# A change to a kernel

A Trainium2 kernel in raw Bass. Each change is traced through the code before it is run; then its result is given, and at the end why.

## The inputs

The reference program's inputs, by name, type and shape:

~~~text
x: float32 [16, 224, 512]
ctx_768: float32 [16, 750, 384]
L0_xattn_Wq: float32 [512, 512]
L0_xattn_bq: float32 [512]
L0_xattn_Wk: float32 [512, 384]
L0_xattn_bk: float32 [512]
L0_xattn_Wv: float32 [512, 384]
L0_xattn_bv: float32 [512]
L0_xattn_Wo: float32 [512, 512]
L0_xattn_bo: float32 [512]
L0_ffn_w1: float32 [8, 512, 256]
L0_ffn_b1: float32 [8, 256]
L0_ffn_w2: float32 [8, 256, 512]
L0_ffn_b2: float32 [8, 512]
L0_ffn_centroids: float32 [8, 512]
L0_ffn_w_route: float32 [8, 512]
~~~

## The kernel

This version passes the check below. Parts that the changes do not touch are left out, as marked.

~~~python
from contextlib import ExitStack
import concourse.bass as bass
from concourse import mybir
F32 = mybir.dt.float32
F32R = mybir.dt.float32r
ALU = mybir.AluOpType
ACT = mybir.ActivationFunctionType
AX = mybir.AxisListType
P = 128
B, NQ, D = 16, 224, 512
NKV, C = 750, 384
H, HD = 16, 32
SCALE = 1.0 / float(HD) ** 0.5
EPS = 1e-5
DC, CC = D // P, C // P
QT, QP = 2, NQ // 2
KT, KP = 6, NKV // 6
GH = 4
NG = H // GH
NCH = KT // 2
HALF = ((0, 376), (374, 376))
KHALF = ((0, 376), (376, 374))
ONES_ROW = 96
I32 = mybir.dt.int32
RSQRT_SEED = float(0x5F3759DF)
RSQRT_STEPS = 12
SCRATCH = {}
def rsqrt(dve, done, before, src, eps, guard, v, y, tmp, first=0, last=RSQRT_STEPS):
# ... lines 29 to 42 left out
def wait_all(eng, *waits):
    counts = [n if isinstance(n, int) else eng.snap(eng.to_reg(n)) for _, n in waits]
    for (semaphore, _), n in zip(waits, counts):
        eng.wait_ge(semaphore, n)
GROUPS = B * NG
SB, MB = 2, 3
OS = 5
XU = GH * NQ // P
LAST = 5
LN_STEPS, Y_STEPS, LATE_STEPS = 8, 16, 2 * RSQRT_STEPS + 3
LATE = B - 1
E, DE = 8, 256
TT = B * QT
NORM_EPS2 = 1e-24
FT = E * DE // P
TB = 512
NB = B * NQ // TB
TILES = (2 * B * NQ + E * (P - 1)) // P
LC = TILES + 1
DUMP = B * NQ
W_PIECES = 2 * E
ACT_EARLY = E + 3
XG, YO = 6, 4
CHUNK = 8
CHUNKS = TT // CHUNK
ROWS = 3 * CHUNK
WIDE = D + 4
MASKED = -1e30
GAP_STEP = 8
C_LOADS = 5
# ... lines 73 to 91 left out
UNITS = misc_units()
def attention_phase(nc, *args):
    SCRATCH["attention"] = args
def expert_phase(nc, x1_d, w1, b1, w2, b2, centroids, w_route, ident_d, gates_dram, out):
    x, ctxT, wqT, bq, wkT, bk, wvT, bv, woT, bo, ident, x1 = SCRATCH["attention"]
    with ExitStack() as es:
        start = -(-nc.sbuf_base // 32) * 32
        es.enter_context(nc.sbuf_tensor("arena", [P, (nc.sbuf_top - start) // 4 - 8], F32))
        def region(at):
            here = [at]
            def take(name, shape, dt=F32):
                offset, size = here[0], 4
                for n in shape[1:]:
                    size *= n
                here[0] += -(-size // 32) * 32
                return nc.alloc_sbuf_tensor_at(name, shape, dt, offset=offset)
            return take, here
        def sem(name):
            return es.enter_context(nc.semaphore(name))
        rows = nc.dram_tensor("rows_d", (2 * DUMP + YO, WIDE), F32, kind="Internal").ap()
        sb, here = region(start)
# ... lines 113 to 131 left out
        zone_c = here[0]
# ... lines 133 to 138 left out
        o_s = sb("o_s", [P, NQ])
        rw = sb("rw", [P, DC, 2 * E])
        mneg = sb("mneg", [XU, P], F32R)
        here[0] = zone_end = max(here[0], zone_c + 4 * (E * D + ROWS * P + TT * LC))
        bq_s, bk_s, bv_s = sb("bq_s", [P, NG]), sb("bk_s", [P, NG]), sb("bv_s", [P, NG])
        id_s = sb("id_s", [P, P])
        lgs = sb("lgs", [P, TT, E])
# ... lines 146 to 154 left out
        in_a, end_a = region(start)
        w1_h, w1_l = in_a("w1_h", [P, E, DC, DE], F32R), in_a("w1_l", [P, E, DC, DE], F32R)
        b1_hl, ones_r = in_a("b1_hl", [P, E, DE], F32R), in_a("ones_r", [P, P], F32R)
        b1_s, lane = in_a("b1_s", [P, 2 * E]), in_a("lane", [P, 1])
        iota, token = in_a("iota", [P, P]), in_a("token", [P, TT])
        assert end_a[0] <= last_at
        table_t, table_x = in_a("table_t", [P, LC], I32), in_a("table_x", [P, LC], I32)
        which, which_i = in_a("which", [1, LC]), in_a("which_i", [1, LC], I32)
        count, tiles_f = in_a("count", [P, E], I32), in_a("tiles_f", [P, E])
        ends, bases = in_a("ends", [P, E]), in_a("bases", [P, E])
        need = in_a("need", [1, YO, LC], I32)
        low, high = in_a("low", [P, 2, TT]), in_a("high", [P, 2, TT])
        empty, slot_f, later = in_a("empty", [P, LC]), in_a("slot_f", [P, LC]), in_a("later", [P, LC])
        assert end_a[0] <= zone_b
        in_b, end_b = region(zone_b)
# ... lines 170 to 177 left out
        in_t, end_t = region(after_w2)
        zero, gate4 = in_t("zero", [YO, WIDE]), in_t("gate4", [P, TT, 2, 4])
        first_of_at = end_t[0]
        first_of, cand = in_t("first_of", [P, TT, E]), in_t("cand", [P, TT, E])
        most_at = end_t[0]
        most, runner, best, gap = (in_t(name, [P, TT]) for name in ("most", "runner", "best", "gap"))
        picks, upper, all_one = in_t("picks", [P, 2, TT, E], F32R), in_t("upper", [P, P], F32R), in_t("all_one", [P, P], F32R)
        going = in_t("going", [P, E, 2 * TT])
        totals_at = end_t[0]
        total = in_t("total", [P, E, 2 * TT])
        run, prod, slot = in_t("run", [P, E, 2 * TT]), in_t("prod", [P, E, 2 * TT]), in_t("slot", [P, 2 * TT, E])
        after_totals = end_t[0]
        spot, spot_i, low_i = in_t("spot", [P, 2, TT]), in_t("spot_i", [P, 2, TT], I32), in_t("low_i", [P, 2, TT], I32)
        hot_tok1 = in_t("hot_tok1", [P, TT, LC], F32R)
        assert end_t[0] <= zone_c
        in_e, end_e = region(totals_at)
        hot_eq = in_e("hot_eq", [P, TT, LC])
        assert end_e[0] <= after_totals
        in_p, end_p = region(first_of_at)
        past, landed = in_p("past", [1, LC, E - 1]), in_p("landed", [1, LC])
# ... lines 198 to 202 left out
        y_out = in_c("y_out", [P, YO, D])
        assert end_c[0] <= zone_end
        in_h, end_h = region(xTs_at)
        hot_row, hot_tok0 = in_h("hot_row", [P, ROWS, P], F32R), in_h("hot_tok0", [P, TT, LC], F32R)
        hot_tok = (hot_tok0, hot_tok1)
        assert end_h[0] <= zone_end
        S = es.enter_context(nc.psum_tensor("S", [P, SB, 512], F32))
        X = es.enter_context(nc.psum_tensor("X", [P, 2, 512], F32))
        O = es.enter_context(nc.psum_tensor("O", [P, 512], F32))
        M = es.enter_context(nc.psum_tensor("M", [P, MB, 512], F32))
# ... lines 213 to 224 left out
        bo_added = sem("bo_added")
# ... lines 226 to 240 left out
        made, zeroed, masks = sem("made"), sem("zeroed"), sem("masks")
# ... lines 242 to 246 left out
        place, sums_full = sem("place"), sem("sums_full")
        col_done, row_done, hot_used = sem("col_done"), sem("row_done"), sem("hot_used")
        table_step, table_done, which_done = sem("table_step"), sem("table_done"), sem("which_done")
# ... lines 250 to 265 left out
        def v_of(g):
            t, par = g % NG, g // NG % 2
            if t < 2:
                return v01[:, :, P * t:P * (t + 1)]
            return v23[:, par, :, P * (t - 2):P * (t - 1)]
        def bank_of(kind, n):
            return M[:, UNITS[kind, n][0], :]
        def wait_full(eng, kind, n):
            bank, count = UNITS[kind, n]
            eng.wait_ge(misc_full[bank], count + 1)
        def wait_free(eng, kind, n):
            bank, count = UNITS[kind, n]
            eng.wait_ge(misc_free[bank], count + 1)
        def freed(kind, n):
            return misc_free[UNITS[kind, n][0]]
        def residual_of(b):
            return x_ln if b == B - 1 else x_res
        def roots(b):
            return Y_STEPS * min(b, LATE) + LATE_STEPS * max(0, b - LATE)
        def shifted(b):
            return roots(b) + (LN_STEPS if b < LATE else RSQRT_STEPS + 1)
        def split3(pe, out, lhs, rhs, first, last):
            pe.matmul(out, lhs[0], rhs[0], start=first, stop=False)
            pe.matmul(out, lhs[0], rhs[1], start=False, stop=False)
            return pe.matmul(out, lhs[1], rhs[0], start=False, stop=last)
# ... lines 291 to 293 left out
        XT, HP, Y = S, X, M[:, 0:2, :]
        def ht(i):
            return M[:, 2, :] if i % 2 else O
        with nc.Block() as block:
            @block.sync
            def _(sp):
                def load_w(n, dst, src):
                    sp.dma_start(dst.rearrange("p (c n) -> p c n", n=D),
                                 src.rearrange("(c p) n -> p c n", p=P)).then_inc(w_in[n], 16)
                def load_ctx(b, c):
                    if b:
                        sp.wait_ge(ctx_lo, CC * (b - 1) + c + 1)
                    sp.dma_start(ctx_r[:, c, :], ctxv[b, c]).then_inc(ctx_in[c], 16)
                def load_x(b):
                    if b:
                        wait_full(sp, "xT1", b - 1)
                    sp.dma_start(x_ln[0:QP, :, :], xv[b]).then_inc(x_in, 16)
# ... lines 311 to 319 left out
                def store_x1(b):
                    for qt in range(QT):
                        wait_free(sp, f"O{qt}", b)
                    sp.dma_start(x1v[b], residual_of(b)[0:QP, :, :]).then_inc(x1_out, 16)
                def store_xn(b):
                    sp.wait_ge(yn_done, QT * (b + 1))
                    for i in range(2):
                        sp.dma_start(xnv[b, i], x_res[0:QP, :, :]).then_inc(xn_out, 16)
# ... lines 328 to 346 left out
                def put_max(g):
                    wait_free(sp, "mT", g)
                    sp.dma_start(qst[ONES_ROW:ONES_ROW + 1, g % 2, :, :].bitcast(F32),
                                 mneg[:, :].bitcast(F32)).then_inc(m_in, 16)
# ... lines 351 to 363 left out
                def load_pieces(first, last):
                    for n in range(first, last):
                        src, _, lo = pieces[n]
                        sp.dma_start(lo.bitcast(F32), src).then_inc(ew_in[n], 16)
# ... lines 368 to 417 left out
            def _(pool):
                def ctx_lo_part(b, c):
                    pool.wait_ge(ctx_hi, CC * b + c + 1)
                    if b:
                        wait_full(pool, "V5", b - 1)
                    pool.tensor_tensor(out=ctx_l[:, c, :], in0=ctx_r[:, c, :], in1=ctx_h[:, c, :],
                                       op=ALU.subtract).then_inc(ctx_lo, 1)
                def add_step(g, i):
                    if not 0 <= g < GROUPS or (g == GROUPS - 1 and i >= 3):
                        return
                    p, half = (i + 1) // 2, (i + 1) % 2
                    total = psum_p[0:KP, g % 2, :, :]
                    tiles = [pr[0:KP, (3 * g + p) % 2, :, h, :] for h in range(2)]
                    pool.wait_ge(exp_done, 12 * g + 4 * p + 4)
                    if i == 0:
                        if g >= 2:
                            wait_full(pool, "den", g - 2)
                        pool.tensor_tensor(out=total, in0=tiles[0], in1=tiles[1], op=ALU.add).then_inc(sum_step, 1)
                    else:
                        pool.wait_ge(sum_step, 5 * g + i)
                        pool.tensor_tensor(out=total, in0=total, in1=tiles[half], op=ALU.add).then_inc(sum_step, 1)
                def ctx_low(b):
                    if b < B:
                        for c in range(CC):
                            ctx_lo_part(b, c)
# ... lines 443 to 522 left out
                def constants():
                    wait_full(pool, "K1", GROUPS - 1)
                    pool.iota(iota[:, :], [[1, P]], base=0, channel_multiplier=0,
                              allow_small_or_imprecise_dtypes=True).then_inc(made, 1)
                    pool.iota(lane[:, :], [[1, 1]], base=DUMP + 1, channel_multiplier=1,
                              allow_small_or_imprecise_dtypes=True).then_inc(made, 1)
                    pool.iota(token[:, :], [[QP, TT]], base=1, channel_multiplier=1,
                              allow_small_or_imprecise_dtypes=True).then_inc(made, 1)
                    pool.memset(ones_r[:, :].bitcast(F32), 1.0).then_inc(made, 1)
                    pool.memset(b1_hl[:, :, :].bitcast(F32), 0.0).then_inc(zeroed, 1)
                def after(g):
                    if g == GROUPS - 3:
                        add_bo(B - 1)
                    if g != GROUPS:
                        return
                    constants()
                    pool.wait_ge(pv_done, 3 * GROUPS)
                    wait_full(pool, "den", GROUPS - 1)
                    pool.memset(zero[:, :], 0.0).then_inc(zeroed, 1)
                    pool.memset(gate4[:, :, :, :], 0.0).then_inc(zeroed, 1)
                    pool.iota(first_of[:, :, :], [[0, TT], [-1, E]], base=E, channel_multiplier=0,
                              allow_small_or_imprecise_dtypes=True).then_inc(made, 1)
                    pool.memset(all_one[:, :].bitcast(F32), 1.0).then_inc(made, 1)
                    pool.memset(going[:, :, :], 1.0).then_inc(made, 1)
                    pool.wait_ge(made, 7)
                    pool.memset(going[:, :, 0:1], 0.0).then_inc(made, 1)
                def first(g, b):
                    add_step(g - 1, 3)
                    add_step(g - 1, 4)
                    ln_rsqrt(b + 1)
                    add_step(g, 0)
                    add_step(g, 1)
                    add_step(g, 2)
                    if b < B:
                        add_bo(b - 1)
# ... lines 558 to 564 left out
                def third(g, b):
                    add_step(g - 1, 3)
                    add_step(g - 1, 4)
                    add_step(g, 0)
                    add_step(g, 1)
                    add_step(g, 2)
# ... lines 571 to 612 left out
                def w_split(dst, raw, scale, n):
                    act.wait_ge(w_in[n], 16)
                    act.activation(dst[:, :, :], raw.rearrange("p (c n) -> p c n", n=D), ACT.Copy,
                                   scale=scale).then_inc(w_hi, 1)
                def ctx_hi_part(b, c):
                    act.wait_ge(ctx_in[c], 16 * (b + 1))
                    if b and c == 0:
                        wait_full(act, "K1", NG * b - 1)
                        wait_full(act, "V5", b - 1)
                    act.activation(ctx_h[:, c, :], ctx_r[:, c, :], ACT.Copy).then_inc(ctx_hi, 1)
                def ctx_high(b):
                    if b < B:
                        for c in range(CC):
                            ctx_hi_part(b, c)
# ... lines 627 to 753 left out
                def w_part(n):
                    src, hi, lo = pieces[n]
                    act.wait_ge(ew_in[n], 16)
                    act.activation(hi, lo.bitcast(F32), ACT.Copy).then_inc(ew_hi, 1)
                def after(g):
                    if g == GROUPS - 1:
                        act.wait_ge(b1_full, 1)
                        act.wait_ge(x_full, XU * GROUPS)
                        act.activation(b1_th[:, :], HP[0:2 * E, 0, 0:P], ACT.Copy).then_inc(b1_hi, 1)
                    if g == GROUPS:
                        act.wait_ge(kst_in[1], 48 * (GROUPS // 2))
                        act.wait_ge(qst_in[1], 48 * (GROUPS // 2))
                        act.wait_ge(pv_done, 3 * GROUPS)
                        wait_full(act, "den", GROUPS - 1)
                        act.wait_ge(b1_both, 32)
                        for n in range(ACT_EARLY):
                            w_part(n)
                    if g == GROUPS + NG - 1:
                        for n in range(ACT_EARLY, W_PIECES):
                            w_part(n)
                def first(g, b):
                    q_hi(g + 2)
                    q_apart(g + 2)
                    o_copy(g - 1)
                    exps(g, 0)
                    k_hi(g + 2, 0)
                    exps(g, 1)
                    exps(g, 2)
                    k_hi(g + 2, 1)
                    exps(g, 3)
                    v_out(b, 4)
                    o_hi(g - 1)
                    exps(g, 4)
                    exps(g, 5)
                    v_out(b, 5)
                    exps(g, 6)
                    exps(g, 7)
                    ln_apply(b + 1)
                    exps(g, 8)
                    exps(g, 9)
                    exps(g, 10)
                    exps(g, 11)
                    max_out(g + 1)
# ... lines 797 to 871 left out
                def x_high(i):
                    act.wait_ge(t_full, i + 1)
                    if i >= 2:
                        act.wait_ge(h_full, i - 1)
                    act.activation(xTs[:, 0, i % 2, :, :], XT[:, i % 2, :].rearrange("p (c n) -> p c n", n=P),
                                   ACT.Copy).then_inc(xh_done, 1)
                def gelu(i):
                    act.wait_ge(h_full, i + 1)
                    if i >= 2:
                        act.wait_ge(ht_full, i - 1)
                    act.activation(hid[:, i % 2, :], HP[:, i % 2, 0:DE], ACT.Gelu).then_inc(gelu_done, 1)
# ... lines 883 to 907 left out
            def _(dve):
                def w_rest(dst, hi, raw, scale, n):
                    dve.wait_ge(w_hi, n + 1)
                    dve.scalar_tensor_tensor(out=dst[:, :, :], in0=raw.rearrange("p (c n) -> p c n", n=D),
                                             scalar=scale, in1=hi[:, :, :], op0=ALU.mult,
                                             op1=ALU.subtract).then_inc(w_lo, 1)
# ... lines 914 to 1038 left out
                def w_part(n):
                    src, hi, lo = pieces[n]
                    dve.wait_ge(ew_hi, n + 1)
                    dve.tensor_tensor(out=lo, in0=lo.bitcast(F32), in1=hi, op=ALU.subtract).then_inc(ew_lo, 1)
                def after(g):
                    if g == GROUPS - 1:
                        dve.wait_ge(b1_hi, 1)
                        dve.tensor_tensor(out=b1_tl[:, :], in0=HP[0:2 * E, 0, 0:P], in1=b1_th[:, :],
                                          op=ALU.subtract).then_inc(b1_lo, 1)
                    if g == GROUPS:
                        for n in range(6):
                            w_part(n)
                    if g == GROUPS + 2:
                        dve.wait_ge(made, 8)
                        dve.tensor_scalar(upper[:, :], iota[:, :], float(DUMP + 1), lane[:, 0:1], ALU.add,
                                          ALU.is_gt).then_inc(masks, 1)
                        for n in range(6, 10):
                            w_part(n)
                def first(g, b):
                    maximum(g + 1, 0)
                    q_lo(g + 2)
                    maximum(g + 1, 1)
                    maximum(g + 1, 2)
                    k_lo(g + 2, 0)
                    maximum(g + 1, 3)
                    k_lo(g + 2, 1)
                    invert(g - 1)
                    normalise(g - 1)
                    maximum(g + 1, 4)
                    o_lo(g - 1)
                    maximum(g + 1, 5)
                    maximum(g + 1, 6)
                    keep_logits(b - 2, 0)
                    keep_logits(b - 2, 1)
# ... lines 1073 to 1123 left out
                def over_e(ap):
                    return ap.unsqueeze(2).broadcast_to([QP, TT, E])
                lg, cd, ranks = lgs[0:QP, :, :], cand[0:QP, :, :], first_of[0:QP, :, :]
                p1, p2 = picks[0:QP, 0, :, :], picks[0:QP, 1, :, :]
                m1, m2, bs = most[0:QP, :], runner[0:QP, :], best[0:QP, :]
                gp, g1, g2 = gap[0:QP, :], gate4[0:QP, :, 0, 0], gate4[0:QP, :, 1, 0]
                dve.wait_ge(made, 5)
                wait_free(dve, "lg0", B - 1)
                wait_free(dve, "lg1", B - 1)
                dve.tensor_reduce(m1, lg, AX.X, ALU.max).then_inc(route, 1)
                dve.wait_ge(route, 1)
                dve.tensor_tensor(out=cd, in0=lg, in1=over_e(m1), op=ALU.is_equal).then_inc(route, 1)
# ... lines 1136 to 1157 left out
                dve.wait_ge(x1_out, 16 * B)
                dve.tensor_scalar(g1, gp, 1.0, None, ALU.add).then_inc(route, 1)
                dve.wait_ge(route, 13)
                dve.reciprocal(g1, g1).then_inc(route, 1)
                dve.wait_ge(route, 14)
                dve.tensor_tensor(out=g2, in0=gp, in1=g1, op=ALU.mult).then_inc(route, 1)
                def by_k(ap):
                    return ap.rearrange("p e k -> p k e")
                sums = XT[0:QP, 1, 0:2 * TT * E].rearrange("p (k e) -> p k e", e=E)
                within = XT[0:QP, 0, 0:2 * TT * E].rearrange("p (k e) -> p k e", e=E)
                ends_q, bases_q = ends[0:QP], bases[0:QP]
                totals, runs, prods, slots = total[0:QP], run[0:QP], prod[0:QP], slot[0:QP]
                dve.wait_ge(sums_full, 1)
                dve.wait_ge(made, 8)
                dve.tensor_copy(by_k(totals), sums).then_inc(place, 1)
                dve.wait_ge(place, 1)
                dve.tensor_tensor_scan(runs.rearrange("p e k -> p (e k)"), going[0:QP].rearrange("p e k -> p (e k)"),
                                       totals.rearrange("p e k -> p (e k)"), 0.0, ALU.mult, ALU.add).then_inc(place, 1)
                dve.wait_ge(place, 2)
                dve.tensor_scalar(count[0:QP], runs[:, :, 2 * TT - 1], float(P - 1), None, ALU.add).then_inc(place, 1)
                dve.wait_ge(place, 3)
                dve.tensor_scalar(count[0:QP], count[0:QP], 7, None, ALU.logical_shift_right).then_inc(place, 1)
                dve.wait_ge(place, 4)
                dve.tensor_copy(tiles_f[0:QP], count[0:QP]).then_inc(place, 1)
                dve.wait_ge(place, 5)
                dve.tensor_tensor_scan(ends_q, going[0:QP, 0:E, 1], tiles_f[0:QP], 0.0, ALU.mult, ALU.add).then_inc(place, 1)
                dve.wait_ge(place, 6)
                dve.tensor_tensor(out=bases_q, in0=ends_q, in1=tiles_f[0:QP], op=ALU.subtract).then_inc(place, 1)
                dve.tensor_tensor(out=prods, in0=runs, in1=totals, op=ALU.subtract).then_inc(place, 1)
                dve.wait_ge(place, 8)
                dve.scalar_tensor_tensor(out=prods, in0=bases_q.unsqueeze(2).broadcast_to([QP, E, 2 * TT]),
                                         scalar=float(P), in1=prods, op0=ALU.mult, op1=ALU.add).then_inc(place, 1)
                dve.wait_ge(place, 9)
                dve.tensor_tensor(out=slots, in0=within, in1=by_k(prods), op=ALU.add).then_inc(place, 1)
                dve.wait_ge(place, 10)
                dve.tensor_tensor(out=slots, in0=slots, in1=picks[0:QP].rearrange("p i t e -> p (i t) e").bitcast(F32),
                                  op=ALU.mult).then_inc(place, 1)
                dve.wait_ge(place, 11)
                dve.tensor_reduce(spot[0:QP].rearrange("p i t -> p (i t)"), slots, AX.X, ALU.add).then_inc(place, 1)
                dve.wait_ge(place, 12)
                dve.tensor_copy(spot_i[0:QP], spot[0:QP]).then_inc(place, 1)
                dve.wait_ge(place, 13)
                dve.tensor_scalar(low_i[0:QP], spot_i[0:QP], P - 1, None, ALU.bitwise_and).then_inc(place, 1)
                dve.wait_ge(place, 14)
                dve.tensor_scalar(spot_i[0:QP], spot_i[0:QP], 7, None, ALU.logical_shift_right).then_inc(place, 1)
                dve.tensor_copy(low[0:QP], low_i[0:QP]).then_inc(place, 1)
                dve.wait_ge(place, 16)
                dve.tensor_copy(high[0:QP], spot_i[0:QP]).then_inc(place, 1)
                dve.wait_ge(place, 17)
                def find_columns(i):
                    tiles = iota[0:QP, 0:LC]
                    if i:
                        dve.wait_ge(col_done, 2 * i)
                    dve.tensor_tensor(out=hot_eq[0:QP], in0=tiles.unsqueeze(1).broadcast_to([QP, TT, LC]),
                                      in1=high[0:QP, i, :].unsqueeze(2).broadcast_to([QP, TT, LC]),
                                      op=ALU.is_equal).then_inc(col_done, 1)
                    dve.wait_ge(col_done, 2 * i + 1)
                    dve.tensor_tensor(out=hot_tok[i][0:QP], in0=hot_eq[0:QP],
                                      in1=token[0:QP, :].unsqueeze(2).broadcast_to([QP, TT, LC]),
                                      op=ALU.mult).then_inc(col_done, 1)
                def find_rows(i, c):
                    tt, n = slice(CHUNK * c, CHUNK * (c + 1)), CHUNKS * i + c
                    turn = CHUNK * n % ROWS
                    if n >= ROWS // CHUNK:
                        dve.wait_ge(hot_used, n - ROWS // CHUNK + 1)
                    dve.tensor_tensor(out=hot_row[0:QP, turn:turn + CHUNK, :],
                                      in0=iota[0:QP, :].unsqueeze(1).broadcast_to([QP, CHUNK, P]),
                                      in1=low[0:QP, i, tt].unsqueeze(2).broadcast_to([QP, CHUNK, P]),
                                      op=ALU.is_equal).then_inc(row_done, 1)
                dve.wait_ge(xn_out, 32 * B)
                for i in range(2):
                    find_columns(i)
                    for c in range(CHUNKS):
                        find_rows(i, c)
                dve.tensor_tensor(out=past[:, :, :], in0=iota[0:1, 0:LC].unsqueeze(2).broadcast_to([1, LC, E - 1]),
                                  in1=ends[0:1, 0:E - 1].unsqueeze(1).broadcast_to([1, LC, E - 1]),
                                  op=ALU.is_ge).then_inc(place, 1)
                dve.wait_ge(place, 18)
                dve.tensor_reduce(which[:, :], past[:, :, :], AX.X, ALU.add).then_inc(place, 1)
                dve.wait_ge(place, 19)
                dve.tensor_copy(which_i[:, :], which[:, :]).then_inc(which_done, 1)
                dve.tensor_tensor(out=past[:, :, :], in0=past[:, :, :],
                                  in1=tiles_f[0:1, 0:E - 1].unsqueeze(1).broadcast_to([1, LC, E - 1]),
                                  op=ALU.mult).then_inc(place, 1)
                dve.wait_ge(place, 20)
                dve.tensor_reduce(landed[:, :], past[:, :, :], AX.X, ALU.add).then_inc(place, 1)
                dve.wait_ge(place, 21)
                for n in range(YO):
                    dve.tensor_scalar(need[:, n, :], landed[:, :], float(YO - 1 - n), None, ALU.add).then_inc(place, 1)
                dve.wait_ge(place, 21 + YO)
                dve.tensor_scalar(need[:, :, :], need[:, :, :], 2, None, ALU.logical_shift_right).then_inc(place, 1)
                dve.wait_ge(place, 22 + YO)
                dve.tensor_scalar(need[:, :, :], need[:, :, :], 16.0, 16.0, ALU.mult, ALU.add).then_inc(need_done, 1)
                dve.wait_ge(hot_used, 2 * CHUNKS)
                firsts, seconds = ht(0)[:, 0:LC], ht(1)[:, 0:LC]
                dve.tensor_copy(slot_f[:, :], firsts).then_inc(table_step, 1)
                dve.tensor_scalar(later[:, :], seconds, 0.0, None, ALU.is_gt).then_inc(table_step, 1)
                dve.wait_ge(table_step, 1)
                dve.tensor_tensor(out=slot_f[:, :], in0=seconds, in1=slot_f[:, :], op=ALU.add).then_inc(table_step, 1)
                dve.wait_ge(table_step, 3)
                dve.tensor_scalar(empty[:, :], slot_f[:, :], 0.0, float(DUMP + 1), ALU.is_equal, ALU.mult).then_inc(table_step, 1)
                dve.wait_ge(table_step, 4)
                dve.scalar_tensor_tensor(out=slot_f[:, :], in0=slot_f[:, :], scalar=-1.0, in1=empty[:, :],
                                         op0=ALU.add, op1=ALU.add).then_inc(table_step, 1)
                dve.wait_ge(table_step, 5)
                dve.tensor_copy(table_t[:, :], slot_f[:, :]).then_inc(table_step, 1)
                dve.scalar_tensor_tensor(out=table_x[:, :], in0=slot_f[:, :], scalar=2.0, in1=later[:, :],
                                         op0=ALU.mult, op1=ALU.add).then_inc(table_step, 1)
                dve.wait_ge(table_step, 7)
                dve.tensor_copy(settled[:, :], ones[:, 0:1]).then_inc(table_done, 1)
                for n in range(10, W_PIECES):
                    w_part(n)
                def x_low(i):
                    dve.wait_ge(xh_done, i + 1)
                    dve.tensor_tensor(out=xTs[:, 1, i % 2, :, :], in0=XT[:, i % 2, :].rearrange("p (c n) -> p c n", n=P),
                                      in1=xTs[:, 0, i % 2, :, :], op=ALU.subtract).then_inc(xl_done, 1)
                def h_low(i):
                    dve.wait_ge(hh_done, i + 1)
                    dve.tensor_tensor(out=hTs[:, 1, i % 2, :, :],
                                      in0=ht(i)[:, 0:DE].rearrange("p (c n) -> p c n", n=P),
                                      in1=hTs[:, 0, i % 2, :, :], op=ALU.subtract).then_inc(hl_done, 1)
                def expert_of(i):
                    return dve.value_load(which_i[0:1, i:i + 1], min_val=0, max_val=E - 1)
# ... lines 1281 to 1300 left out
            def _(pe):
                def claim(kind, n):
                    bank, count = UNITS[kind, n]
                    if count:
                        pe.wait_ge(misc_free[bank], count)
                    return M[:, bank, :], misc_full[bank]
# ... lines 1307 to 1476 left out
                def after(g):
                    if g == GROUPS - 1:
                        pe.wait_ge(eb_in, 16)
                        pe.transpose(HP[0:2 * E, 0, 0:P], b1_s[:, :], id_s[:, :]).then_inc(b1_full, 1)
                def first(g, b):
                    score_for_max(g + 1, 0)
                    project_q(g + 2)
                    project_k(g + 2, 0)
                    score_for_max(g + 1, 1)
                    values(g - 1, 2)
                    score(g, 0)
                    score(g, 1)
                    score_for_max(g + 1, 2)
                    project_k(g + 2, 1)
                    score_for_max(g + 1, 3)
                    score(g, 2)
                    denominators(g - 1)
                    project_v(b, 4, 0)
                    score_for_max(g + 1, 4)
                    score(g, 3)
                    score(g, 4)
                    project_v(b, 4, 1)
                    project_v(b, 5, 0)
                    score(g, 5)
                    project_v(b, 5, 1)
                    score_for_max(g + 1, 5)
                    score(g, 6)
                    score(g, 7)
                    values(g, 0)
                    score(g, 8)
                    score_for_max(g + 1, 6)
                    values(g, 1)
                    score(g, 9)
                    logits(b - 2, 0)
                    logits(b - 2, 1)
                    score(g, 10)
                    score(g, 11)
                    transpose_max(g + 1)
# ... lines 1515 to 1614 left out
                for g in range(-2, GROUPS + LAST):
                    (first, second, third, fourth)[g % NG](g, g // NG)
                    after(g)
                pe.wait_ge(masks, 1)
                pe.wait_ge(route, 12)
                flat = picks[0:QP].rearrange("p i t e -> p (i t e)")
                pe.matmul(XT[0:QP, 1, 0:2 * TT * E], all_one[0:QP, 0:QP], flat, start=True, stop=True)
                pe.matmul(XT[0:QP, 0, 0:2 * TT * E], upper[0:QP, 0:QP], flat, start=True, stop=True).then_inc(sums_full, 1)
                for i in range(2):
                    pe.wait_ge(col_done, 2 * (i + 1))
                    for c in range(CHUNKS):
                        pe.wait_ge(row_done, CHUNKS * i + c + 1)
                        for k in range(CHUNK * c, CHUNK * (c + 1)):
                            last = pe.matmul(ht(i)[:, 0:LC], hot_row[0:QP, (TT * i + k) % ROWS, :], hot_tok[i][0:QP, k, :],
                                             start=k == 0, stop=k == TT - 1)
                        last.then_inc(hot_used, 1)
                def fold_x(i):
                    turn = i // XG + 1
                    pe.wait_ge(g_in[i % XG], 16 * turn)
                    if i >= 2:
                        pe.wait_ge(xl_done, i - 1)
                    for c in range(DC):
                        last = pe.transpose(XT[:, i % 2, P * c:P * (c + 1)], xg[:, i % XG, P * c:P * (c + 1)], id_s[:, :])
                    last.then_inc(t_full, 1)
# ... lines 1639 to 1666 left out
                def expert_of(i):
                    return pe.value_load(which_i[0:1, i:i + 1], min_val=0, max_val=E - 1)
# ... lines 1669 to 1688 left out
def kernel(**inputs):
# ... lines 1690 to 1715 left out
    ap = {name: nc.dram_tensor(name, a.shape, _mybir.dt.from_np(a.dtype), kind="ExternalInput").ap()
          for name, a in put.items()}
    out = nc.dram_tensor("out", (B * NQ, D), F32, kind="ExternalOutput").ap()
    x1 = nc.dram_tensor("x1", (B * NQ, D), F32, kind="Internal").ap()
    gates = nc.dram_tensor("gates_dram", (NB, E, TB), F32, kind="Internal").ap()
# ... lines 1721 to 1725 left out
~~~

## The check

Each version is built for the chip and then run in the instruction-level simulator with its race detector on. The run must end, and the outputs must be finite and agree with the reference within bounds. A version can fail by a data race, a semaphore race, a deadlock, NaN or inf, wrong values, a read of memory that it has not written, or a refusal by the build. The simulator fills memory that was never written with NaN and refuses most reads of bytes that still belong to an earlier tile. The race detector takes semaphore waits and drains, with what follows from them, as order. Queue order serves between TensorE's matmuls and transposes, except in the row-tile case below; on another engine it does not order a compute instruction's write after an earlier compute instruction's read, whatever the distance. It also counts as data races, when nothing orders them, two engines on one PSUM bank and 32-partition quadrant, reads included; two matmuls from different row tiles of one tiling mode into one bank and quadrant; and two Pool instructions in which different Q7 cores both read or both write the same 16 partitions, the cores being counted from each operand's start partition. A wait on an engine's compute instruction covers its earlier compute instructions. Most reads of SBUF or PSUM bytes last written under another tensor's name are refused, padding included.

## Change 1, to the kernel above

~~~diff
--- before.py
+++ after.py
@@ -22,6 +22,7 @@
 KHALF = ((0, 376), (376, 374))
 ONES_ROW = 96
 I32 = mybir.dt.int32
+F16 = mybir.dt.float16
 RSQRT_SEED = float(0x5F3759DF)
 RSQRT_STEPS = 12
 SCRATCH = {}
@@ -65,7 +66,7 @@
 XG, YO = 6, 4
 CHUNK = 8
 CHUNKS = TT // CHUNK
-ROWS = 3 * CHUNK
+HALF_TOKENS = B * NQ // 2
 WIDE = D + 4
 MASKED = -1e30
 GAP_STEP = 8
@@ -100,7 +101,7 @@
         def region(at):
             here = [at]
             def take(name, shape, dt=F32):
-                offset, size = here[0], 4
+                offset, size = here[0], 2 if dt == F16 else 4
                 for n in shape[1:]:
                     size *= n
                 here[0] += -(-size // 32) * 32
@@ -139,7 +140,7 @@
         o_s = sb("o_s", [P, NQ])
         rw = sb("rw", [P, DC, 2 * E])
         mneg = sb("mneg", [XU, P], F32R)
-        here[0] = zone_end = max(here[0], zone_c + 4 * (E * D + ROWS * P + TT * LC))
+        here[0] = zone_end = max(here[0], zone_c + 4 * E * D + 2 * (2 * TT * P + TT * LC))
         bq_s, bk_s, bv_s = sb("bq_s", [P, NG]), sb("bk_s", [P, NG]), sb("bv_s", [P, NG])
         id_s = sb("id_s", [P, P])
         lgs = sb("lgs", [P, TT, E])
@@ -156,14 +157,16 @@
         w1_h, w1_l = in_a("w1_h", [P, E, DC, DE], F32R), in_a("w1_l", [P, E, DC, DE], F32R)
         b1_hl, ones_r = in_a("b1_hl", [P, E, DE], F32R), in_a("ones_r", [P, P], F32R)
         b1_s, lane = in_a("b1_s", [P, 2 * E]), in_a("lane", [P, 1])
-        iota, token = in_a("iota", [P, P]), in_a("token", [P, TT])
+        iota, token, upper_half = in_a("iota", [P, P]), in_a("token", [P, TT]), in_a("upper_half", [P, TT])
+        token16 = in_a("token16", [P, TT], F16)
         assert end_a[0] <= last_at
         table_t, table_x = in_a("table_t", [P, LC], I32), in_a("table_x", [P, LC], I32)
         which, which_i = in_a("which", [1, LC]), in_a("which_i", [1, LC], I32)
         count, tiles_f = in_a("count", [P, E], I32), in_a("tiles_f", [P, E])
         ends, bases = in_a("ends", [P, E]), in_a("bases", [P, E])
         need = in_a("need", [1, YO, LC], I32)
-        low, high = in_a("low", [P, 2, TT]), in_a("high", [P, 2, TT])
+        low, high = in_a("low", [P, 2, TT], F16), in_a("high", [P, 2, TT], F16)
+        above = in_a("above", [P, LC])
         empty, slot_f, later = in_a("empty", [P, LC]), in_a("slot_f", [P, LC]), in_a("later", [P, LC])
         assert end_a[0] <= zone_b
         in_b, end_b = region(zone_b)
@@ -181,17 +184,17 @@
         first_of, cand = in_t("first_of", [P, TT, E]), in_t("cand", [P, TT, E])
         most_at = end_t[0]
         most, runner, best, gap = (in_t(name, [P, TT]) for name in ("most", "runner", "best", "gap"))
-        picks, upper, all_one = in_t("picks", [P, 2, TT, E], F32R), in_t("upper", [P, P], F32R), in_t("all_one", [P, P], F32R)
+        picks, behind, all_one = in_t("picks", [P, E, 2, TT], F32R), in_t("behind", [P, P], F32R), in_t("all_one", [P, P], F32R)
         going = in_t("going", [P, E, 2 * TT])
         totals_at = end_t[0]
-        total = in_t("total", [P, E, 2 * TT])
-        run, prod, slot = in_t("run", [P, E, 2 * TT]), in_t("prod", [P, E, 2 * TT]), in_t("slot", [P, 2 * TT, E])
+        run, prod, slot = in_t("run", [P, E, 2 * TT]), in_t("prod", [P, E, 2 * TT]), in_t("slot", [P, E, 2 * TT])
         after_totals = end_t[0]
         spot, spot_i, low_i = in_t("spot", [P, 2, TT]), in_t("spot_i", [P, 2, TT], I32), in_t("low_i", [P, 2, TT], I32)
-        hot_tok1 = in_t("hot_tok1", [P, TT, LC], F32R)
+        row16, tile16 = in_t("row16", [P, P, CHUNK], F16), in_t("tile16", [P, LC, TT], F16)
+        hot_tok1 = in_t("hot_tok1", [P, LC, TT], F16)
         assert end_t[0] <= zone_c
         in_e, end_e = region(totals_at)
-        hot_eq = in_e("hot_eq", [P, TT, LC])
+        hot_eq = in_e("hot_eq", [P, LC, TT], F16)
         assert end_e[0] <= after_totals
         in_p, end_p = region(first_of_at)
         past, landed = in_p("past", [1, LC, E - 1]), in_p("landed", [1, LC])
@@ -203,7 +206,7 @@
         y_out = in_c("y_out", [P, YO, D])
         assert end_c[0] <= zone_end
         in_h, end_h = region(xTs_at)
-        hot_row, hot_tok0 = in_h("hot_row", [P, ROWS, P], F32R), in_h("hot_tok0", [P, TT, LC], F32R)
+        hot_row, hot_tok0 = in_h("hot_row", [P, 2 * CHUNKS, P, CHUNK], F16), in_h("hot_tok0", [P, LC, TT], F16)
         hot_tok = (hot_tok0, hot_tok1)
         assert end_h[0] <= zone_end
         S = es.enter_context(nc.psum_tensor("S", [P, SB, 512], F32))
@@ -526,7 +529,7 @@
                               allow_small_or_imprecise_dtypes=True).then_inc(made, 1)
                     pool.iota(lane[:, :], [[1, 1]], base=DUMP + 1, channel_multiplier=1,
                               allow_small_or_imprecise_dtypes=True).then_inc(made, 1)
-                    pool.iota(token[:, :], [[QP, TT]], base=1, channel_multiplier=1,
+                    pool.iota(token[:, :], [[QP, TT]], base=-HALF_TOKENS, channel_multiplier=1,
                               allow_small_or_imprecise_dtypes=True).then_inc(made, 1)
                     pool.memset(ones_r[:, :].bitcast(F32), 1.0).then_inc(made, 1)
                     pool.memset(b1_hl[:, :, :].bitcast(F32), 0.0).then_inc(zeroed, 1)
@@ -546,6 +549,13 @@
                     pool.memset(going[:, :, :], 1.0).then_inc(made, 1)
                     pool.wait_ge(made, 7)
                     pool.memset(going[:, :, 0:1], 0.0).then_inc(made, 1)
+                    pool.iota(row16[:, :, :], [[1, P], [0, CHUNK]], base=0, channel_multiplier=0,
+                              allow_small_or_imprecise_dtypes=True).then_inc(made, 1)
+                    pool.iota(tile16[:, :, :], [[1, LC], [0, TT]], base=0, channel_multiplier=0,
+                              allow_small_or_imprecise_dtypes=True).then_inc(made, 1)
+                    pool.tensor_scalar(upper_half[:, :], token[:, :], 0.0, None, ALU.is_ge).then_inc(made, 1)
+                    pool.wait_ge(made, 11)
+                    pool.tensor_tensor(out=token16[:, :], in0=token[:, :], in1=upper_half[:, :], op=ALU.add).then_inc(made, 1)
                 def first(g, b):
                     add_step(g - 1, 3)
                     add_step(g - 1, 4)
@@ -1050,8 +1060,8 @@
                             w_part(n)
                     if g == GROUPS + 2:
                         dve.wait_ge(made, 8)
-                        dve.tensor_scalar(upper[:, :], iota[:, :], float(DUMP + 1), lane[:, 0:1], ALU.add,
-                                          ALU.is_gt).then_inc(masks, 1)
+                        dve.tensor_scalar(behind[:, :], iota[:, :], float(DUMP + 1), lane[:, 0:1], ALU.add,
+                                          ALU.is_le).then_inc(masks, 1)
                         for n in range(6, 10):
                             w_part(n)
                 def first(g, b):
@@ -1124,7 +1134,7 @@
                 def over_e(ap):
                     return ap.unsqueeze(2).broadcast_to([QP, TT, E])
                 lg, cd, ranks = lgs[0:QP, :, :], cand[0:QP, :, :], first_of[0:QP, :, :]
-                p1, p2 = picks[0:QP, 0, :, :], picks[0:QP, 1, :, :]
+                p1, p2 = (picks[0:QP, :, i, :].rearrange("p e t -> p t e") for i in range(2))
                 m1, m2, bs = most[0:QP, :], runner[0:QP, :], best[0:QP, :]
                 gp, g1, g2 = gap[0:QP, :], gate4[0:QP, :, 0, 0], gate4[0:QP, :, 1, 0]
                 dve.wait_ge(made, 5)
@@ -1163,67 +1173,60 @@
                 dve.tensor_tensor(out=g2, in0=gp, in1=g1, op=ALU.mult).then_inc(route, 1)
                 def by_k(ap):
                     return ap.rearrange("p e k -> p k e")
-                sums = XT[0:QP, 1, 0:2 * TT * E].rearrange("p (k e) -> p k e", e=E)
-                within = XT[0:QP, 0, 0:2 * TT * E].rearrange("p (k e) -> p k e", e=E)
+                sums = XT[0:QP, 1, 0:2 * TT * E]
+                behinds = XT[0:QP, 0, 0:2 * TT * E].rearrange("p (e k) -> p e k", e=E)
                 ends_q, bases_q = ends[0:QP], bases[0:QP]
-                totals, runs, prods, slots = total[0:QP], run[0:QP], prod[0:QP], slot[0:QP]
+                runs, prods, slots = run[0:QP], prod[0:QP], slot[0:QP]
                 dve.wait_ge(sums_full, 1)
                 dve.wait_ge(made, 8)
-                dve.tensor_copy(by_k(totals), sums).then_inc(place, 1)
+                dve.tensor_tensor_scan(runs.rearrange("p e k -> p (e k)"), going[0:QP].rearrange("p e k -> p (e k)"), sums,
+                                       0.0, ALU.mult, ALU.add).then_inc(place, 1)
                 dve.wait_ge(place, 1)
-                dve.tensor_tensor_scan(runs.rearrange("p e k -> p (e k)"), going[0:QP].rearrange("p e k -> p (e k)"),
-                                       totals.rearrange("p e k -> p (e k)"), 0.0, ALU.mult, ALU.add).then_inc(place, 1)
+                dve.tensor_scalar(count[0:QP], runs[:, :, 2 * TT - 1], float(P - 1), None, ALU.add).then_inc(place, 1)
                 dve.wait_ge(place, 2)
-                dve.tensor_scalar(count[0:QP], runs[:, :, 2 * TT - 1], float(P - 1), None, ALU.add).then_inc(place, 1)
+                dve.tensor_scalar(count[0:QP], count[0:QP], 7, None, ALU.logical_shift_right).then_inc(place, 1)
                 dve.wait_ge(place, 3)
-                dve.tensor_scalar(count[0:QP], count[0:QP], 7, None, ALU.logical_shift_right).then_inc(place, 1)
+                dve.tensor_copy(tiles_f[0:QP], count[0:QP]).then_inc(place, 1)
                 dve.wait_ge(place, 4)
-                dve.tensor_copy(tiles_f[0:QP], count[0:QP]).then_inc(place, 1)
+                dve.tensor_tensor_scan(ends_q, going[0:QP, 0:E, 1], tiles_f[0:QP], 0.0, ALU.mult, ALU.add).then_inc(place, 1)
                 dve.wait_ge(place, 5)
-                dve.tensor_tensor_scan(ends_q, going[0:QP, 0:E, 1], tiles_f[0:QP], 0.0, ALU.mult, ALU.add).then_inc(place, 1)
+                dve.tensor_tensor(out=bases_q, in0=ends_q, in1=tiles_f[0:QP], op=ALU.subtract).then_inc(place, 1)
                 dve.wait_ge(place, 6)
-                dve.tensor_tensor(out=bases_q, in0=ends_q, in1=tiles_f[0:QP], op=ALU.subtract).then_inc(place, 1)
-                dve.tensor_tensor(out=prods, in0=runs, in1=totals, op=ALU.subtract).then_inc(place, 1)
+                dve.scalar_tensor_tensor(out=prods, in0=bases_q.unsqueeze(2).broadcast_to([QP, E, 2 * TT]),
+                                         scalar=float(P), in1=runs, op0=ALU.mult, op1=ALU.add).then_inc(place, 1)
+                dve.wait_ge(place, 7)
+                dve.tensor_tensor(out=slots, in0=prods, in1=behinds, op=ALU.subtract).then_inc(place, 1)
                 dve.wait_ge(place, 8)
-                dve.scalar_tensor_tensor(out=prods, in0=bases_q.unsqueeze(2).broadcast_to([QP, E, 2 * TT]),
-                                         scalar=float(P), in1=prods, op0=ALU.mult, op1=ALU.add).then_inc(place, 1)
+                dve.tensor_tensor(out=slots, in0=slots, in1=picks[0:QP].rearrange("p e i t -> p e (i t)").bitcast(F32),
+                                  op=ALU.mult).then_inc(place, 1)
                 dve.wait_ge(place, 9)
-                dve.tensor_tensor(out=slots, in0=within, in1=by_k(prods), op=ALU.add).then_inc(place, 1)
+                dve.tensor_reduce(spot[0:QP].rearrange("p i t -> p (i t)"), by_k(slots), AX.X, ALU.add).then_inc(place, 1)
                 dve.wait_ge(place, 10)
-                dve.tensor_tensor(out=slots, in0=slots, in1=picks[0:QP].rearrange("p i t e -> p (i t) e").bitcast(F32),
-                                  op=ALU.mult).then_inc(place, 1)
+                dve.tensor_copy(spot_i[0:QP], spot[0:QP]).then_inc(place, 1)
                 dve.wait_ge(place, 11)
-                dve.tensor_reduce(spot[0:QP].rearrange("p i t -> p (i t)"), slots, AX.X, ALU.add).then_inc(place, 1)
+                dve.tensor_scalar(low_i[0:QP], spot_i[0:QP], P - 1, None, ALU.bitwise_and).then_inc(place, 1)
                 dve.wait_ge(place, 12)
-                dve.tensor_copy(spot_i[0:QP], spot[0:QP]).then_inc(place, 1)
-                dve.wait_ge(place, 13)
-                dve.tensor_scalar(low_i[0:QP], spot_i[0:QP], P - 1, None, ALU.bitwise_and).then_inc(place, 1)
-                dve.wait_ge(place, 14)
                 dve.tensor_scalar(spot_i[0:QP], spot_i[0:QP], 7, None, ALU.logical_shift_right).then_inc(place, 1)
                 dve.tensor_copy(low[0:QP], low_i[0:QP]).then_inc(place, 1)
-                dve.wait_ge(place, 16)
+                dve.wait_ge(place, 14)
                 dve.tensor_copy(high[0:QP], spot_i[0:QP]).then_inc(place, 1)
-                dve.wait_ge(place, 17)
+                dve.wait_ge(place, 15)
                 def find_columns(i):
-                    tiles = iota[0:QP, 0:LC]
                     if i:
                         dve.wait_ge(col_done, 2 * i)
-                    dve.tensor_tensor(out=hot_eq[0:QP], in0=tiles.unsqueeze(1).broadcast_to([QP, TT, LC]),
-                                      in1=high[0:QP, i, :].unsqueeze(2).broadcast_to([QP, TT, LC]),
+                    dve.tensor_tensor(out=hot_eq[0:QP], in0=tile16[0:QP],
+                                      in1=high[0:QP, i, :].unsqueeze(1).broadcast_to([QP, LC, TT]),
                                       op=ALU.is_equal).then_inc(col_done, 1)
                     dve.wait_ge(col_done, 2 * i + 1)
                     dve.tensor_tensor(out=hot_tok[i][0:QP], in0=hot_eq[0:QP],
-                                      in1=token[0:QP, :].unsqueeze(2).broadcast_to([QP, TT, LC]),
+                                      in1=token16[0:QP, :].unsqueeze(1).broadcast_to([QP, LC, TT]),
                                       op=ALU.mult).then_inc(col_done, 1)
                 def find_rows(i, c):
                     tt, n = slice(CHUNK * c, CHUNK * (c + 1)), CHUNKS * i + c
-                    turn = CHUNK * n % ROWS
-                    if n >= ROWS // CHUNK:
-                        dve.wait_ge(hot_used, n - ROWS // CHUNK + 1)
-                    dve.tensor_tensor(out=hot_row[0:QP, turn:turn + CHUNK, :],
-                                      in0=iota[0:QP, :].unsqueeze(1).broadcast_to([QP, CHUNK, P]),
-                                      in1=low[0:QP, i, tt].unsqueeze(2).broadcast_to([QP, CHUNK, P]),
+                    dve.tensor_tensor(out=hot_row[0:QP, n], in0=row16[0:QP],
+                                      in1=low[0:QP, i, tt].unsqueeze(1).broadcast_to([QP, P, CHUNK]),
                                       op=ALU.is_equal).then_inc(row_done, 1)
+                dve.wait_ge(made, 12)
                 dve.wait_ge(xn_out, 32 * B)
                 for i in range(2):
                     find_columns(i)
@@ -1232,38 +1235,42 @@
                 dve.tensor_tensor(out=past[:, :, :], in0=iota[0:1, 0:LC].unsqueeze(2).broadcast_to([1, LC, E - 1]),
                                   in1=ends[0:1, 0:E - 1].unsqueeze(1).broadcast_to([1, LC, E - 1]),
                                   op=ALU.is_ge).then_inc(place, 1)
-                dve.wait_ge(place, 18)
+                dve.wait_ge(place, 16)
                 dve.tensor_reduce(which[:, :], past[:, :, :], AX.X, ALU.add).then_inc(place, 1)
-                dve.wait_ge(place, 19)
+                dve.wait_ge(place, 17)
                 dve.tensor_copy(which_i[:, :], which[:, :]).then_inc(which_done, 1)
                 dve.tensor_tensor(out=past[:, :, :], in0=past[:, :, :],
                                   in1=tiles_f[0:1, 0:E - 1].unsqueeze(1).broadcast_to([1, LC, E - 1]),
                                   op=ALU.mult).then_inc(place, 1)
-                dve.wait_ge(place, 20)
+                dve.wait_ge(place, 18)
                 dve.tensor_reduce(landed[:, :], past[:, :, :], AX.X, ALU.add).then_inc(place, 1)
-                dve.wait_ge(place, 21)
+                dve.wait_ge(place, 19)
                 for n in range(YO):
                     dve.tensor_scalar(need[:, n, :], landed[:, :], float(YO - 1 - n), None, ALU.add).then_inc(place, 1)
-                dve.wait_ge(place, 21 + YO)
+                dve.wait_ge(place, 19 + YO)
                 dve.tensor_scalar(need[:, :, :], need[:, :, :], 2, None, ALU.logical_shift_right).then_inc(place, 1)
-                dve.wait_ge(place, 22 + YO)
+                dve.wait_ge(place, 20 + YO)
                 dve.tensor_scalar(need[:, :, :], need[:, :, :], 16.0, 16.0, ALU.mult, ALU.add).then_inc(need_done, 1)
                 dve.wait_ge(hot_used, 2 * CHUNKS)
                 firsts, seconds = ht(0)[:, 0:LC], ht(1)[:, 0:LC]
                 dve.tensor_copy(slot_f[:, :], firsts).then_inc(table_step, 1)
-                dve.tensor_scalar(later[:, :], seconds, 0.0, None, ALU.is_gt).then_inc(table_step, 1)
+                dve.tensor_scalar(later[:, :], seconds, 0.0, None, ALU.not_equal).then_inc(table_step, 1)
                 dve.wait_ge(table_step, 1)
                 dve.tensor_tensor(out=slot_f[:, :], in0=seconds, in1=slot_f[:, :], op=ALU.add).then_inc(table_step, 1)
                 dve.wait_ge(table_step, 3)
-                dve.tensor_scalar(empty[:, :], slot_f[:, :], 0.0, float(DUMP + 1), ALU.is_equal, ALU.mult).then_inc(table_step, 1)
+                dve.tensor_scalar(empty[:, :], slot_f[:, :], 0.0, float(DUMP - HALF_TOKENS), ALU.is_equal,
+                                  ALU.mult).then_inc(table_step, 1)
+                dve.tensor_scalar(above[:, :], slot_f[:, :], 0.0, None, ALU.is_gt).then_inc(table_step, 1)
                 dve.wait_ge(table_step, 4)
-                dve.scalar_tensor_tensor(out=slot_f[:, :], in0=slot_f[:, :], scalar=-1.0, in1=empty[:, :],
+                dve.scalar_tensor_tensor(out=slot_f[:, :], in0=slot_f[:, :], scalar=float(HALF_TOKENS), in1=empty[:, :],
                                          op0=ALU.add, op1=ALU.add).then_inc(table_step, 1)
-                dve.wait_ge(table_step, 5)
+                dve.wait_ge(table_step, 6)
+                dve.tensor_tensor(out=slot_f[:, :], in0=slot_f[:, :], in1=above[:, :], op=ALU.subtract).then_inc(table_step, 1)
+                dve.wait_ge(table_step, 7)
                 dve.tensor_copy(table_t[:, :], slot_f[:, :]).then_inc(table_step, 1)
                 dve.scalar_tensor_tensor(out=table_x[:, :], in0=slot_f[:, :], scalar=2.0, in1=later[:, :],
                                          op0=ALU.mult, op1=ALU.add).then_inc(table_step, 1)
-                dve.wait_ge(table_step, 7)
+                dve.wait_ge(table_step, 9)
                 dve.tensor_copy(settled[:, :], ones[:, 0:1]).then_inc(table_done, 1)
                 for n in range(10, W_PIECES):
                     w_part(n)
@@ -1617,16 +1624,16 @@
                     after(g)
                 pe.wait_ge(masks, 1)
                 pe.wait_ge(route, 12)
-                flat = picks[0:QP].rearrange("p i t e -> p (i t e)")
+                flat = picks[0:QP].rearrange("p e i t -> p (e i t)")
                 pe.matmul(XT[0:QP, 1, 0:2 * TT * E], all_one[0:QP, 0:QP], flat, start=True, stop=True)
-                pe.matmul(XT[0:QP, 0, 0:2 * TT * E], upper[0:QP, 0:QP], flat, start=True, stop=True).then_inc(sums_full, 1)
+                pe.matmul(XT[0:QP, 0, 0:2 * TT * E], behind[0:QP, 0:QP], flat, start=True, stop=True).then_inc(sums_full, 1)
                 for i in range(2):
                     pe.wait_ge(col_done, 2 * (i + 1))
                     for c in range(CHUNKS):
                         pe.wait_ge(row_done, CHUNKS * i + c + 1)
                         for k in range(CHUNK * c, CHUNK * (c + 1)):
-                            last = pe.matmul(ht(i)[:, 0:LC], hot_row[0:QP, (TT * i + k) % ROWS, :], hot_tok[i][0:QP, k, :],
-                                             start=k == 0, stop=k == TT - 1)
+                            last = pe.matmul(ht(i)[:, 0:LC], hot_row[0:QP, CHUNKS * i + c, :, k % CHUNK],
+                                             hot_tok[i][0:QP, :, k], start=k == 0, stop=k == TT - 1)
                         last.then_inc(hot_used, 1)
                 def fold_x(i):
                     turn = i // XG + 1
~~~

### Trace

1. Hunks in order.
- `F16` is added; `ROWS` gives way to `HALF_TOKENS` = 1792; `take` sizes F16 at 2 bytes.
- `zone_end` formula changes.
- New in_a tensors `upper_half`, `token16`, `above`; `low` and `high` become F16.
- `picks` becomes [P,E,2,TT]; `upper` becomes `behind`; `total` is removed; `slot` is transposed; `row16`, `tile16` are new; `hot_tok1`, `hot_eq`, `hot_row`, `hot_tok0` become F16 with new shapes.
- Pool: `token` base is -1792; five new instructions on `made`.
- DVE: `behind` uses `is_le`; `p1`, `p2` are strided views; the `place` chain is renumbered; `find_columns` and `find_rows` are rewritten; the `hot_used` ring wait is removed; `made >= 12` is added; the `table_step` chain is longer.
- PE: new `flat` order, `behind`, F16 matmuls with strided operands.

2. Constants. TT = 32, CHUNKS = 4, TILES = (7168+1016)//128 = 63, LC = 64, DUMP = 3584, QP = 112.

3. Space.
- zone_c: old 4·(4096+3072+2048) = 36864; new 16384+2·(8192+2048) = 36864. `hot_row` 8·128·8·2 = 16384 plus `hot_tok0` 4096 is 20480, equal to the old 12288+8192.
- in_t: −2048 (`total`), +2048 (`row16`), +4096 (`tile16`), `hot_tok1` 8192→4096: net 0.
- `hot_eq` is 4096 against run+prod+slot = 6144, so it fits.
- in_a before `last_at`: +128+64 = 192 bytes. Then −256 (`low`, `high`) +256 (`above`): net +192 at `zone_b`. `last_at` and `zone_b` are defined in left-out lines, so the margin cannot be formed.

4. Does `made` still count safely? `constants()` gives 1–4, `first_of` 5, `all_one` 6, `going` 7, wait 7, `going[:, :, 0:1]` 8, `row16` 9, `tile16` 10, `upper_half` 11, wait 11, `token16` 12. `upper_half` reads `token` (increment 3), covered by `pool.wait_ge(made, 7)`. `token16` reads `upper_half` after `wait_ge(made, 11)`. DVE's waits on 8 now have increments 9–11 issued behind them with no Pool wait between. The check's rule that a wait on an engine's compute instruction covers its earlier compute instructions makes 8 name the memset. DVE reads `row16`, `tile16`, `token16` only after `dve.wait_ge(made, 12)`.

5. Q7 cores. Every new Pool operand starts at partition 0 with 128 partitions, so core k touches its own 16. No operand is in PSUM. The five new instructions write four... corrected: there are four new Pool instructions (two iotas, `tensor_scalar`, `tensor_tensor`), matching counts 9–12, each writing its own tensor.

6. Are the new Pool writes ordered after earlier users of those bytes? `row16` and `tile16` lie in in_t below `zone_c`, where `slot`…`hot_tok1` lay. Pool writes them after `constants()`, `pv_done >= 3*GROUPS` and `wait_full(pool, "den", GROUPS - 1)`. Before the change Pool wrote in_t only up to the end of `going`; bytes past that were written by DVE after the whole attention loop. `row16` now starts 6144+768 bytes past `totals_at` and `tile16` ends at +13056, and both are written at g = GROUPS, while the loop runs to GROUPS+LAST−1. If a late attention buffer (normalised output, residual) overlays those bytes, this write is early. The layout of `after_w2` is left out, so this stays open as a possible race. `upper_half` and `token16` sit before the `last_at` assert with `token`, and are written later than `token` is.

7. Token encoding. `token` = −1792 + 112·tt + p, range −1792..1791 for p < 112. Adding `upper_half` gives −1792..−1 and 1..1792, never 0, and all are exact in F16 (integers up to 2048). Partitions 112–127 reach 1808, also exact. Decoding:
- token 0: v = −1792, empty 0, above 0, result 0.
- token 1792: v = 1, 1+1792−1 = 1792.
- token 3583: v = 1792, result 3583.
- empty slot: 1792+1792−0 = 3584 = DUMP, as the old −1+3585.
`later` uses `not_equal`, which is right for negative values. `low` ≤ 127 and `high` ≤ 63 are exact.

8. Slot arithmetic. Old `upper[p,j]` = (j+3585 > 3585+p) = j > p, so `within[m]` counts partitions below m. New `behind[p,j]` = j ≤ p counts partitions ≥ m, which is total − within. New slot = base·128 + runs − behind = base·128 + runs − total + within, the old value. `flat` in (e i t) order matches `behinds` "(e k)", `runs` and `going` reset at k = 0. `by_k(slots)` gives p k e, reduced over e into (i t). Both matmul outputs are 512 columns, one bank each. The scan now has one PSUM tensor input, as does `slots = prods − behinds`; the PSUM page of the Trainium skill allows one. The bodies writing `p1`, `p2` are left out; the views keep shape [QP,TT,E].

9. `place` counts. Scan 1, count 2, shift 3, `tiles_f` 4, `ends` 5, `bases` 6, `prods` 7, `slots` 8, 9, `spot` 10, `spot_i` 11, `low_i` 12, shift 13, `low` 14, `high` 15. Each wait precedes its reader. The in-place shift of `spot_i` follows `low_i`'s read through `wait_ge(place, 12)`. `past` 16, `which` 17, then after wait 17 the in-place `past` write 18, `landed` 19, `need` 20–23, wait 23, shift 24, wait 24. From `past` on, all are the old values minus 2.

10. `hot_eq` overlay. It now covers `run` and `prod`. Their last reads are increments 7 and 8, both covered by `wait_ge(place, 15)`. Nothing reads `run` or `prod` afterwards. The second write of `hot_eq` waits for `col_done >= 2`.

11. Removed ring wait. `hot_row[0:QP, n]` has n = 0..7, each written once. PE reads index 4i+c after `row_done >= 4i+c+1`: first 0 at 1, last 7 at 8. No slot is reused, so the dropped `hot_used` wait guarded nothing that remains. `xn_out >= 32*B` still precedes the writes, and the byte span is unchanged. `hot_used` still reaches 8.

12. `table_step`. Copy 1, `later` 2, wait 1, add 3, wait 3, `empty` 4, `above` 5, then `dve.wait_ge(table_step, 4)`, then `scalar_tensor_tensor(out=slot_f, in0=slot_f, ...)` as 6. Does anything order that write after `above`'s read of `slot_f`? The wait for 4 names `empty` and covers only earlier instructions. `above` is increment 5 and reads `slot_f[:, :]`. The next DVE instruction writes all of `slot_f`. No wait for 5 and no drain lies between them, and the check states that queue order off TensorE does not order a write after an earlier read. This is an unordered write-after-read on every schedule. Compare the add at 3: it writes `slot_f` after the copy (waited) and `later` does not touch `slot_f`, so that one is ordered. The rest holds: wait 6 covers `above` and the write, subtract 7, wait 7, tables 8 and 9, wait 9.

13. Matmul operands. Both are F16 into fp32 PSUM. `lhsT` is [112,128] with step 8, `rhs` [112,64] with step 32. Partitions come from dim 0 and addresses are 32-byte aligned plus even offsets. Whether the builder accepts a strided stationary operand, an F16 iota or F16 VectorE outputs is not shown in the printed lines; the TensorE page of the Trainium skill gives column steps up to 1,024 elements for the fast load, which 8 meets.

14. Weighing. A build refusal (192 extra bytes against asserts whose bounds are unseen, F16 outputs) would come first but no printed line shows one. The early Pool writes of step 6 are a possible race only. The write to `slot_f` after `above`'s read in step 12 is certain on every schedule. Values and counts otherwise trace correctly. The forecast is a data race on `slot_f`.

Verdict before the run: it fails with a data race (chance of passing: 5 in 100).

### Result

The version passed the check. It also gave the right result on a Trainium2 chip.

## Why change 1 passed

A near version failed with a data race:

~~~text
RaceCondition: Single-core race (core 0)
READ(x_ln_60) without proper synchronization with prior op WRITE(token16_130) which is Pool instruction #788, but this READ is only synchronized with Pool instructions through #778.
Prior Instruction I-5885 :  PL TensorTensor wait:S[made]>=11 out=[dt.float16@token16_130_set:[[32, 128], [1, 32]]] in=[dt.float32@token_117_set:[[32, 128], [1, 32]], dt.float32@upper_half_118_set:[[32, 128], [1, 32]]] op=AluOpType.add  update:S[made]++1
[cut]
~~~

From that version to this one:

~~~diff
--- before.py
+++ after.py
@@ -159,4 +159,5 @@
         b1_s, lane = in_a("b1_s", [P, 2 * E]), in_a("lane", [P, 1])
         iota, token, upper_half = in_a("iota", [P, P]), in_a("token", [P, TT]), in_a("upper_half", [P, TT])
+        token16 = in_a("token16", [P, TT], F16)
         assert end_a[0] <= last_at
         table_t, table_x = in_a("table_t", [P, LC], I32), in_a("table_x", [P, LC], I32)
@@ -166,5 +167,4 @@
         need = in_a("need", [1, YO, LC], I32)
         low, high = in_a("low", [P, 2, TT], F16), in_a("high", [P, 2, TT], F16)
-        token16 = in_a("token16", [P, TT], F16)
         above = in_a("above", [P, LC])
         empty, slot_f, later = in_a("empty", [P, LC]), in_a("slot_f", [P, LC]), in_a("later", [P, LC])
~~~

The risky place is where `token16` lives. Pool writes it in `after(g)` at `g == GROUPS`, while the loop runs on to `GROUPS + LAST - 1` and `residual_of(B - 1)` is still `x_ln`.

In the near version `token16` was taken after `low, high`, past `assert end_a[0] <= last_at`. The message shows that its 64 bytes per partition (32 F16 elements) then overlapped `x_ln`: `WRITE(token16_130)` is Pool #788 (I-5885, waiting only on `made>=11`), and `READ(x_ln_60)` is synchronized with Pool only through #778. The reader is cut from the message; it is likely a late reader of the last batch's residual.

The deciding rule comes from the message: two engines' accesses to the same bytes, one of them a write, need a semaphore chain, whatever names they carry. The code supplies the protection. This version takes `token16` beside `iota`, `token` and `upper_half`, before the assert, where Pool's other early in_a writes land. The tensors after the assert, such as `low`, `high` and `above`, are written by DVE only after `dve.wait_ge(x1_out, 16 * B)`, which likely protected them in the passing kernel. `last_at` is defined in left-out lines, so that it marks the start of `x_ln` is inferred. The near version on a chip: not run.

The trace in hindsight. Step 12 went wrong in taking this as sure to be reported: "This is an unordered write-after-read on every schedule." Its counts hold (`empty` 4, `above` 5, wait 4, write 6), and the passing version has these lines, yet no race was reported. The step assumed that any VectorE write after an earlier read is flagged, and quoted but did not weigh the writer's form: `out=slot_f[:, :], in0=slot_f[:, :]` rewrites in place what it reads itself. Whether that is why it was accepted is not shown; the check's wording, taken literally, would flag it, and no run isolates the reason. The Trainium skill's "VectorE: DVE Perf Modes" measures stale read-after-write; step 14's "certain on every schedule" was false as a forecast and the chance of 5 in 100 was too low.

Step 6 noted that `token16` sits "before the `last_at` assert" and rightly raised no race on it; the near version shows that this placement is the protection. Its possible race on `row16` and `tile16` did not appear. Step 1's "five new instructions" is four, as step 5 corrected.

To carry over. When a change adds a tensor to a hand-laid, overlapping SBUF arena and writes it before the previous phase ends, check which side of the layout assert it is taken on and whether the old occupant of those bytes is still read. A same-engine VectorE write after a read, where the writer works in place, was not flagged here and is a possible fault, not a certain one.
